# Deeper expert-slot ring placed in the input buffer, shared load semaphores per ring slot, and a paced output loop on GpSimd

A Trainium2 kernel in raw Bass, reviewed for correctness before it was run.

## The reference

~~~python
import numpy as np
import jax
import jax.numpy as jnp
def _softmax(x, axis=-1):
    return jax.nn.softmax(x, axis=axis)
def _gelu(x):
    return jax.nn.gelu(x, approximate=True)
def _silu(x):
    return jax.nn.silu(x)
def _sigmoid(x):
    return jax.nn.sigmoid(x)
def _layernorm(x, axis=-1, eps=1e-05):
    m = jnp.mean(x, axis=axis, keepdims=True)
    v = jnp.var(x, axis=axis, keepdims=True)
    return (x - m) / jnp.sqrt(v + eps)
def _scatter_add(tgt, idx, src, axis=0):
    return tgt.at[idx].add(src)
def _segment_sum(src, seg, n):
    return jax.ops.segment_sum(src, seg, n)
kernel_name = 'mk_adj_ffn_d1_adj_r2_e6e06a'
def setup_inputs(seed: int=0):
    np.random.seed(seed)
    _w = jnp.asarray
    def _rec_inputs():
        import jax
        import jax.numpy as jnp
        _gk = jax.random.key(seed)
        x = -0.0002928 + 1 * jax.random.normal(jax.random.fold_in(_gk, 1), (128, 64, 128), jnp.float32)
        _a = jax.random.bernoulli(jax.random.fold_in(_gk, 2), 0.125, (128, 64, 64))
        _a = jnp.logical_or(_a, jnp.swapaxes(_a, -1, -2))
        _a = jnp.logical_or(_a, jnp.eye(64, dtype=bool))
        _af = _a.astype(jnp.float32)
        _af = _af * jax.random.uniform(jax.random.fold_in(_gk, 3), (128, 64, 64), jnp.float32, 0.05, 1)
        adj = _af
        return (x, adj)
    x, adj = _rec_inputs()
    def _L0_gnn_setup():
        import jax, jax.numpy as jnp
        import numpy as np
        B, N, D, H = (8, 1024, 128, 512)
        RMS_EPS = 1e-06
        def _rmsnorm(h, w, eps=RMS_EPS):
            var = jnp.mean(jnp.square(h), axis=-1, keepdims=True)
            return h * jax.lax.rsqrt(var + eps) * w
        key = jax.random.key(seed)
        ks = jax.random.split(key, 5)
        x = jax.random.normal(ks[0], (B, N, D), dtype=jnp.float32)
        adjacency = jax.random.uniform(ks[1], (B, N, N), dtype=jnp.float32)
        epsilon = jnp.zeros((), dtype=jnp.float32)
        W1 = jax.random.normal(ks[2], (D, H), dtype=jnp.float32) * (1.0 / np.sqrt(D))
        b1 = jnp.zeros((H,), dtype=jnp.float32)
        rms_weight = jnp.ones((H,), dtype=jnp.float32)
        W2 = jax.random.normal(ks[3], (H, D), dtype=jnp.float32) * (1.0 / np.sqrt(H))
        b2 = jnp.zeros((D,), dtype=jnp.float32)
        return {'x': x, 'adjacency': adjacency, 'epsilon': epsilon, 'W1': W1, 'b1': b1, 'rms_weight': rms_weight, 'W2': W2, 'b2': b2}
    _L0_gnn_all = _L0_gnn_setup()
    _L0_gnn_in = {k: v for k, v in _L0_gnn_all.items() if k in ('epsilon', 'W1', 'b1', 'rms_weight', 'W2', 'b2')}
    del _L0_gnn_all
    def _L0_ffn_setup():
        import jax, jax.numpy as jnp
        import numpy as np
        TOP_K = 2
        key = jax.random.key(seed)
        ks = jax.random.split(key, 4)
        B, L, D, H, E = (8, 2048, 128, 512, 8)
        s = 0.02
        return {'x': jax.random.normal(ks[0], (B, L, D), jnp.float32), 'Wg': jax.random.normal(ks[1], (D, E), jnp.float32) * s, 'bg': jnp.zeros((E,), jnp.float32), 'W1': jax.random.normal(ks[2], (E, D, H), jnp.float32) * s, 'b1': jnp.zeros((E, H), jnp.float32), 'W2': jax.random.normal(ks[3], (E, H, D), jnp.float32) * s, 'b2': jnp.zeros((E, D), jnp.float32)}
    _L0_ffn_all = _L0_ffn_setup()
    _L0_ffn_in = {k: v for k, v in _L0_ffn_all.items() if k in ('Wg', 'bg', 'W1', 'b1', 'W2', 'b2')}
    del _L0_ffn_all
    return {'x': x, 'adj': adj, 'L0_gnn_epsilon': _L0_gnn_in['epsilon'], 'L0_gnn_W1': _L0_gnn_in['W1'], 'L0_gnn_b1': _L0_gnn_in['b1'], 'L0_gnn_rms_weight': _L0_gnn_in['rms_weight'], 'L0_gnn_W2': _L0_gnn_in['W2'], 'L0_gnn_b2': _L0_gnn_in['b2'], 'L0_ffn_Wg': _L0_ffn_in['Wg'], 'L0_ffn_bg': _L0_ffn_in['bg'], 'L0_ffn_W1': _L0_ffn_in['W1'], 'L0_ffn_b1': _L0_ffn_in['b1'], 'L0_ffn_W2': _L0_ffn_in['W2'], 'L0_ffn_b2': _L0_ffn_in['b2']}
def reference(x, adj, L0_gnn_epsilon, L0_gnn_W1, L0_gnn_b1, L0_gnn_rms_weight, L0_gnn_W2, L0_gnn_b2, L0_ffn_Wg, L0_ffn_bg, L0_ffn_W1, L0_ffn_b1, L0_ffn_W2, L0_ffn_b2):
    import jax
    import jax.numpy as jnp
    def _L0_gnn_ref(x, adjacency, epsilon, W1, b1, rms_weight, W2, b2):
        import jax, jax.numpy as jnp
        import numpy as np
        B, N, D, H = (8, 1024, 128, 512)
        RMS_EPS = 1e-06
        def _rmsnorm(h, w, eps=RMS_EPS):
            var = jnp.mean(jnp.square(h), axis=-1, keepdims=True)
            return h * jax.lax.rsqrt(var + eps) * w
        neighbor_sum = jnp.einsum('bnm,bmd->bnd', adjacency, x)
        agg = epsilon * x + neighbor_sum
        h = jnp.einsum('bnd,dh->bnh', agg, W1) + b1
        h = jax.nn.silu(_rmsnorm(h, rms_weight))
        out = jnp.einsum('bnh,hd->bnd', h, W2) + b2
        return out
    def _L0_ffn_ref(x, Wg, bg, W1, b1, W2, b2):
        import jax, jax.numpy as jnp
        import numpy as np
        TOP_K = 2
        B, L, D = x.shape
        E = W1.shape[0]
        xf = x.reshape(-1, D)
        gate_logits = xf @ Wg + bg
        top_w, top_i = jax.lax.top_k(gate_logits, TOP_K)
        top_w = jax.nn.softmax(top_w, axis=-1)
        w_dense = jnp.sum(jax.nn.one_hot(top_i, E, dtype=xf.dtype) * top_w[..., None], axis=1)
        out = jnp.zeros_like(xf)
        for e in range(E):
            h = jax.nn.gelu(xf @ W1[e] + b1[e], approximate=False)
            out = out + w_dense[:, e:e + 1] * (h @ W2[e] + b2[e])
        return out.reshape(B, L, D)
    x = x + _L0_gnn_ref(_layernorm(x, axis=-1), adj, L0_gnn_epsilon, L0_gnn_W1, L0_gnn_b1, L0_gnn_rms_weight, L0_gnn_W2, L0_gnn_b2)
    x = x + _L0_ffn_ref(_layernorm(x, axis=-1), L0_ffn_Wg, L0_ffn_bg, L0_ffn_W1, L0_ffn_b1, L0_ffn_W2, L0_ffn_b2)
    return x
_drawn_inputs = setup_inputs
def setup_inputs(seed=0):
    import zlib
    import numpy as np
    out = dict(_drawn_inputs(seed))
    spreads = {'L0_gnn_b1': (0.0, 0.295),
     'L0_gnn_rms_weight': (1.0, 0.2),
     'L0_gnn_b2': (0.0, 0.1),
     'L0_ffn_bg': (0.0, 0.1),
     'L0_ffn_b1': (0.0, 0.566),
     'L0_ffn_b2': (0.0, 0.1)}
    factors = {}
    for name, (base, spread) in spreads.items():
        noise = np.random.default_rng([zlib.crc32(name.encode()), seed]).standard_normal(out[name].shape)
        drawn = base * np.exp(spread * noise) if base else spread * noise
        out[name] = jnp.asarray(drawn.astype(out[name].dtype))
    for name, factor in factors.items():
        out[name] = (out[name] * factor).astype(out[name].dtype)
    return out
~~~

## The kernel before

This version passed the check below.

Parts that the change does not touch are left out, as marked.

~~~python
from contextlib import ExitStack
import numpy as np
import concourse.bass as bass
from concourse import mybir
F32 = mybir.dt.float32
BF16 = mybir.dt.bfloat16
I32 = mybir.dt.int32
U32 = mybir.dt.uint32
ALU = mybir.AluOpType
ACT = mybir.ActivationFunctionType
AX = mybir.AxisListType
P = 128
JT = 4
GROUP = JT * P
SLOTS = 128
TOP_K = 2
RING = 16
BLOCKS = 6
LN_EPS = 1e-5
RMS_EPS = 1e-6
EARLY_GROUPS = 12
SECOND_GROUPS = 4
STATS_FROM = 5
TOKEN, PLACE, WEIGHT, MEAN, RSTD, X2 = 0, 1, 2, 4, 5, 6
WID = X2 + P
FWD = WID + P
class Chain:
    def __init__(self, engine, sem):
        self.engine, self.sem, self.n = engine, sem, 0
    def link(self, instruction):
        self.n += 1
        instruction.then_inc(self.sem, 1)
        self.engine.wait_ge(self.sem, self.n)
def moe_gnn(nc, x, x_t, adj_t, epsilon, g_w1, g_b1, vectors, g_w2, g_b2, f_wg, f_bg, f_w1, f_w2, f_b2, out):
    T, D = out.shape
    H = g_w1.shape[1]
    E = f_wg.shape[1]
    NODES = 64
    C = H // P
    G = T // GROUP
    KE = TOP_K * E
    ZW = P + E
    PAY = X2 + ZW
    REGION = T + SLOTS
    DUMMY = E * REGION
    TILES = (T + E * (SLOTS - 1)) // SLOTS
    NT = TOP_K * TILES
    EARLY = (EARLY_GROUPS * GROUP - E * (SLOTS - 1)) // SLOTS
    SECONDS = (SECOND_GROUPS * GROUP - E * (SLOTS - 1)) // SLOTS
    BLOCK = 2 * C * P + C + P
    OB1, OB2, OW2 = C * P, C * P + C, C * P + C + P
    NV = vectors.shape[0]
    GRW, GB2, FB1 = 0, C, C + 1
    XT_RING, ADJ_RING = 4, 8
    AHEAD, LAG, TURNS, GELUS = 6, 2, 3, 4
    assert EARLY >= RING + KE and D == P and C == 4 and G > 8 and SLOTS == P
    with ExitStack() as ctx:
        def sb(name, shape, dt=F32):
            return ctx.enter_context(nc.sbuf_tensor(name, shape, dt))
        def sem(name):
            return ctx.enter_context(nc.semaphore(name))
        rows = [nc.dram_tensor(f"dispatched_rows{k}", (DUMMY + SLOTS, WID), F32).ap() for k in range(TOP_K)]
        forwarded = nc.dram_tensor("forwarded_rows", (DUMMY + SLOTS, FWD), F32).ap()
        rrms_rows = nc.dram_tensor("rrms_rows", (2, GROUP), F32).ap()
# ... lines 65 to 74 left out
        region_base = sb("region_base", [P, KE])
        pad_rows = sb("pad_rows", [P, FWD])
        eps_col = sb("eps_col", [P, 1])
        bg_all = sb("bg_all", [P, E])
# ... lines 79 to 90 left out
        w1b_t, w2_t = (spare[:, i * H:(i + 1) * H].rearrange("p (c d) -> p c d", c=C) for i in (3, 4))
        xs = sb("xs", [P, G * JT, P])
        xs_t = sb("xs_t", [P, XT_RING, GROUP])
        adj_in = sb("adj_in", [P, ADJ_RING, JT, NODES])
        adj_blocks = sb("adj_blocks", [P, 4, JT, P])
        stats1 = sb("stats1", [P, JT, 6])
# ... lines 97 to 103 left out
        xn_shift = sb("xn_shift", [P, 2, JT])
        agg = sb("agg", [P, 3, GROUP])
        prod = sb("prod", [P, GROUP])
        mean_sq0 = sb("mean_sq0", [P, JT])
        sum_sq = sb("sum_sq", [P, JT])
        rrms0 = sb("rrms0", [P, JT])
        agg_r = sb("agg_r", [P, 2, GROUP])
        hidden = sb("hidden", [P, C, GROUP])
        payload = sb("payload", [P, G * JT, PAY])
        scaled = sb("scaled", [P, JT, E])
# ... lines 114 to 131 left out
        taken_cum = sb("taken_cum", [P, KE])
        taken = sb("taken", [P, KE])
        taken_step = sb("taken_step", [P, KE])
        tile_first = sb("tile_first", [P, 1])
        first_row = sb("first_row", [P, TOP_K])
        skip = sb("skip", [P, KE])
        passed = sb("passed", [P, KE])
        skipped = sb("skipped", [P, KE])
        tile_expert = sb("tile_expert", [P, TOP_K])
        tile_row = sb("tile_row", [P, TOP_K])
        over = sb("over", [P, TOP_K])
        early_expert = sb("early_expert", [P, TOP_K], I32)
        early_row = sb("early_row", [P, TOP_K], I32)
        expert_tab = sb("expert_tab", [P, TOP_K], I32)
        row_tab = sb("row_tab", [P, TOP_K], I32)
        slot_rows = sb("slot_rows", [P, RING, FWD])
        slot_n = sb("slot_n", [P, AHEAD + 1, P])
        slot_t = sb("slot_t", [P, TURNS, SLOTS])
        gelu_t = adj_in[:].rearrange("p r j n -> p (r j n)").rearrange("p (t c s) -> p t c s", t=GELUS, c=C)
        y_bias = sb("y_bias", [P, 2, P])
        rrms_all = slot_rows[:, 8:12, :].rearrange("p r w -> p (r w)")[:, 0:GROUP]
        ps = ctx.enter_context(nc.psum_tensor("ps", [P, 8, 512], F32))
        H_BANKS, X2_BANK, AGG_BANK, QR_BANK, SM_BANK = 3, 3, 5, 6, 7
        PR, TO = 64, 192
        SPREAD_FROM = 3
        LAST_GATE, LAST_RANKS, LAST_FIRSTS = 9, 9, 11
        SECONDS_FROM = 3
        TURN_BANK, Y_BANK, FH_BANKS = 5, X2_BANK, 3
        x_loaded = [sem(f"x_loaded{g}") for g in range(G)]
        adj_loaded = [sem(f"adj_loaded{g}") for g in range(G)]
        xt_loaded = [sem(f"xt_loaded{g}") for g in range(G)]
        w1_loaded = sem("w1_loaded")
        b1_loaded = sem("b1_loaded")
        eps_loaded = sem("eps_loaded")
        gate_loaded = sem("gate_loaded")
        w2_loaded = sem("w2_loaded")
        experts_loaded = sem("experts_loaded")
        pool_consts = sem("pool_consts")
        setup_pe = sem("setup_pe")
        setup_act = sem("setup_act")
        setup_dve = sem("setup_dve")
        eps_ready = sem("eps_ready")
        clear_chain = sem("clear_chain")
        ln1_chain = sem("ln1_chain")
        var1_ready = sem("var1_ready")
        rstd_stored = sem("rstd_stored")
# ... lines 178 to 192 left out
        rrms_stored = sem("rrms_stored")
        rrms_spread = sem("rrms_spread")
        agg_r_ready = sem("agg_r_ready")
        h_done = sem("h_done")
# ... lines 197 to 213 left out
        table_chain = sem("table_chain")
        ends_ready = sem("ends_ready")
        padded = sem("padded")
        early_table_ready = sem("early_table_ready")
        tables_ready = sem("tables_ready")
        slots_loaded = [sem(f"slots_loaded{r}") for r in range(RING)]
        slots_normed = sem("slots_normed")
        slots_turned = sem("slots_turned")
        slots_copied = sem("slots_copied")
        block_ready = sem("block_ready")
        fh_done = sem("fh_done")
        gelu_ready = sem("gelu_ready")
        y_done = sem("y_done")
        y_chain = sem("y_chain")
        y_ready = sem("y_ready")
        added = [sem(f"added{r}") for r in range(RING)]
        prior_loaded = [sem(f"prior_loaded{i}") for i in range(SECONDS)]
        def q_bank(g):
            return 2 if g == 1 else QR_BANK
        def live(g):
            return 0 <= g < G
        def after(engine, semaphore, value):
            if value >= 1:
                engine.wait_ge(semaphore, value)
        def cols(g):
            return slice(g * JT, (g + 1) * JT)
        def rstd1_of(g):
            return rstd1[:, cols(g)] if g < STATS_FROM else powers[:, g - STATS_FROM + 1, 2, :]
        def mean_sq_of(g):
            return powers_in[:, g - 1, 0, :] if g else mean_sq0[:]
        def rrms_of(g, j):
# ... lines 245 to 256 left out
            if i < EARLY:
                place = early_row[i:i + 1, 0:1]
            elif i < TILES:
                place = row_tab[i - EARLY:i - EARLY + 1, 0:1]
            elif i < TILES + SECONDS:
                place = early_row[i - TILES:i - TILES + 1, 1:2]
            else:
                place = row_tab[i - TILES - SECONDS:i - TILES - SECONDS + 1, 1:2]
            return engine.value_load(place, min_val=0, max_val=DUMMY)
        block = ctx.enter_context(nc.Block())
        @block.sync
        def _(sp):
            def load_x(g):
                sp.dma_start(xs[:, cols(g), :], x[:, cols(g), :]).then_inc(x_loaded[g], 16)
            def load_adj(g):
                sp.dma_start(adj_in[:, g % ADJ_RING, :, :], adj_t[:, cols(g), :]).then_inc(adj_loaded[g], 16)
            def load_xt(g):
                sp.dma_start(xs_t[:, g % XT_RING, :],
                             x_t[:, g * GROUP:(g + 1) * GROUP]).then_inc(xt_loaded[g], 16)
            load_x(0)
            load_adj(0)
            sp.wait_ge(x_loaded[0], 16)
            for g in range(1, G):
                load_x(g)
                if g < ADJ_RING:
                    load_adj(g)
                if g == 1:
                    sp.dma_start(w2e[:, :, 0:P], g_w2.rearrange("(c p) d -> p c d", p=P)).then_inc(w2_loaded, 16)
                    sp.dma_start(bg_all[:], f_bg.to_broadcast([P, E])).then_inc(w2_loaded, 16)
                if g <= XT_RING:
                    load_xt(g - 1)
            for e in range(E):
                blk = experts[:, e * BLOCK:(e + 1) * BLOCK]
                sp.dma_start(blk[:, 0:H], f_w1[e]).then_inc(experts_loaded, 16)
                sp.dma_start(blk[:, OW2:BLOCK].rearrange("p (c d) -> p c d", c=C),
                             f_w2[e].rearrange("(c p) d -> p c d", p=P)).then_inc(experts_loaded, 16)
                sp.dma_start(blk[:, OB2:OB2 + P],
                             f_b2[e:e + 1, :].to_broadcast([P, P])).then_inc(experts_loaded, 16)
            def spread(g):
                sp.wait_ge(agg_r_ready, g)
                sp.wait_ge(rrms_raised, g)
                sp.dma_start(rrms_rows[g % 2].rearrange("(p j) -> p j", j=JT),
                             powers[:, g - 1, 0, :]).then_inc(rrms_stored, 16)
                sp.wait_ge(rrms_stored, 16 * (g - SPREAD_FROM + 1))
                sp.dma_start(rrms_all, rrms_rows[g % 2:g % 2 + 1, :].to_broadcast([P, GROUP])).then_inc(rrms_spread, 16)
            for g in range(XT_RING, G):
                if g + XT_RING < G:
                    sp.wait_ge(adj_ready, g + XT_RING - ADJ_RING + 1)
                    load_adj(g + XT_RING)
                sp.wait_ge(l2_done, g - XT_RING + 1)
                load_xt(g)
                if g - 2 >= SPREAD_FROM:
                    spread(g - 2)
            spread(G - 2)
            sp.wait_ge(pool_consts, 5)
            sp.dma_start(rows[0][DUMMY:DUMMY + SLOTS, :], pad_rows[:, 0:WID]).then_inc(padded, 16)
            sp.dma_start(forwarded[DUMMY:DUMMY + SLOTS, :], pad_rows[:]).then_inc(padded, 16)
            def pad(g):
                end = sp.value_load(region_end[0:1, g:g + 1], min_val=0, max_val=DUMMY - SLOTS)
                if g < E:
# ... lines 317 to 319 left out
            def load_slots(i):
                r = i % RING
                if i >= RING:
                    sp.wait_ge(added[r], 16 * (i // RING))
                first = row_of(sp, i)
                if i < TILES + SECONDS:
                    sp.dma_start(slot_rows[:, r, 0:WID],
                                 rows[i // TILES][bass.ds(first, SLOTS), :]).then_inc(slots_loaded[r], 16)
                else:
                    sp.dma_start(slot_rows[:, r, :],
                                 forwarded[bass.ds(first, SLOTS), :]).then_inc(slots_loaded[r], 16)
                return first
            def load_prior(i, first):
                sp.dma_start(slot_rows[:, i % RING, WID:FWD],
                             forwarded[bass.ds(first, SLOTS), WID:FWD]).then_inc(prior_loaded[i - TILES], 16)
            sp.wait_ge(early_table_ready, 1)
            sp.wait_ge(early_dispatched, 16 * JT * EARLY_GROUPS)
            for i in range(RING):
                if i < 4:
                    sp.wait_ge((h_done, h_done, prefix_done, l2_done)[i],
# ... lines 340 to 345 left out
                if i == 0:
                    spread(G - 1)
            for i in range(RING, EARLY):
                load_slots(i)
                if i == EARLY - 2 * E:
# ... lines 351 to 362 left out
            firsts = [load_slots(i) for i in range(TILES, TILES + SECONDS)]
            for i in range(TILES + SECONDS - RING, TILES):
                sp.wait_ge(added[i % RING], 16 * (i // RING + 1))
            for i in range(TILES, TILES + SECONDS, 2):
                load_slots(SECONDS + TILES + (i - TILES) // 2)
                load_prior(i, firsts[i - TILES])
                load_prior(i + 1, firsts[i + 1 - TILES])
            for i in range(TILES + SECONDS + SECONDS // 2, NT):
                load_slots(i)
            for r in range(RING):
                sp.wait_ge(added[r], 16 * len(range(r, NT, RING)))
        @block.gpsimd
        def _(pool):
# ... lines 376 to 390 left out
            def pow_ln1(g):
                pool.wait_ge(var1_ready, g + 1)
                pool.tensor_tensor(rstd1[:, cols(g)], var1[:, cols(g)], neg_half[:, 0:JT],
                                   ALU.pow).then_inc(rstd1_ready, 1)
            def pow_rms0():
# ... lines 396 to 406 left out
                pool.tensor_tensor(powers[:, s, 1:last, :], powers_in[:, s, 1:last, :],
                                   neg_half[:, 0:(last - 1) * JT].rearrange("p (a j) -> p a j", j=JT),
                                   ALU.pow).then_inc(powers_ready, 1)
            def dispatch(g, j, k):
                if k == 1:
                    signal = second_dispatched
                else:
                    signal = early_dispatched if g < EARLY_GROUPS else late_dispatched
                pool.wait_ge(rows_ready, g + 1)
                pool.wait_ge(rstd_stored, g + 1)
                pool.indirect_dma_start(
                    rows[k], bass.IndirectOffsetOnAxis(row_idx[:, g, j * TOP_K + k:j * TOP_K + k + 1], 0),
                    payload[:, g * JT + j, 0:WID], None).then_inc(signal, 16)
            def second(n):
                dispatch(n // JT, n % JT, 1)
            def write_tile(i):
                r = i % RING
                pool.wait_ge(y_ready, i + 1)
                if i < TILES:
                    place = bass.IndirectOffsetOnAxis(slot_rows[:, r, PLACE:PLACE + 1].bitcast(I32), 0)
                    pool.indirect_dma_start(forwarded, place, slot_rows[:, r, :], None, bounds_check=DUMMY - 1,
                                            oob_is_err=False).then_inc(added[r], 16)
                else:
                    token = bass.IndirectOffsetOnAxis(slot_rows[:, r, TOKEN:TOKEN + 1].bitcast(I32), 0)
                    pool.indirect_dma_start(out, token, slot_rows[:, r, WID:FWD], None, bounds_check=T - 1,
                                            oob_is_err=False).then_inc(added[r], 16)
            pow_ln1(0)
            pow_ln1(1)
            pool.iota(tile_no[:], [[1, 1]], base=0, channel_multiplier=1,
                      allow_small_or_imprecise_dtypes=True)
            pool.memset(pad_rows[:, TOKEN:PLACE + 1].bitcast(I32), DUMMY)
# ... lines 438 to 464 left out
                        pool.wait_ge(l2_done, s + 1)
                    else:
                        pool.wait_ge(fh_done, 5)
                    dispatch(s - 2, 2, 0)
                    if s + 1 < G:
                        pool.wait_ge(h_done, C * (s + 1) + 1)
                    else:
                        pool.wait_ge(fh_done, 1 if s < G else 6)
                    dispatch(s - 2, 3, 0)
            for i in range(NT):
                if LAST_FIRSTS <= i < LAST_FIRSTS + JT:
                    dispatch(G - 1, i - LAST_FIRSTS, 0)
                if 0 <= (i - RING) // 4 < SECOND_GROUPS * JT - (G - SECONDS_FROM) and i % 4 == RING % 4:
                    second(G - SECONDS_FROM + (i - RING) // 4)
                write_tile(i)
        @block.tensor
        def _(pe):
            def bank(b, first, width):
                return ps[:, b, first:first + width]
            def busy(count):
                for _ in range(count):
                    pe.matmul(bank(SM_BANK, 0, P), ones[:], ones[:], start=True, stop=True)
            def setup_w1_t():
                pe.wait_ge(setup_dve, 1)
                for c in range(C):
                    mm = pe.transpose(bank(1, c * P, P), w1b[:, c * P:(c + 1) * P], ident[:])
                mm.then_inc(setup_pe, 1)
            def setup_quad():
                pe.wait_ge(setup_act, 1)
                for c in range(C):
                    mm = pe.matmul(bank(2, 0, P), w1b_t[:, c, :], w1b_t[:, c, :],
# ... lines 496 to 513 left out
            def aggregate(g):
                pe.wait_ge(xn_ready, g + 1)
                pe.wait_ge(adj_ready, g + 1)
                after(pe, agg_copied, g)
                for j in range(JT):
                    mm = pe.matmul(bank(AGG_BANK, j * P, P), xn[:, g % 3, j, :], adj_blocks[:, g % 4, j, :],
                                   start=True, stop=True)
                mm.then_inc(agg_done, 1)
            def quadratic(g):
# ... lines 523 to 525 left out
                if g > SPREAD_FROM:
                    pe.wait_ge(ms_ready, g)
                pe.matmul(bank(q_bank(g), 0, GROUP), quad[:], agg[:, g % 3, :],
                          start=True, stop=True).then_inc(q_done, 1)
            def sum_squares(g):
# ... lines 531 to 534 left out
            def spread(g):
# ... lines 536 to 539 left out
                for j in range(JT):
                    mm = pe.transpose(bank(QR_BANK, j * P, P), rrms_of(g, j).to_broadcast([P, P]), ident[:])
                mm.then_inc(spread_done, 1)
            def first_layer(s, chunks):
                pe.wait_ge(agg_r_ready, s + 1)
                for c in chunks:
                    n = C * s + c
                    after(pe, hidden_ready, n - H_BANKS + 1)
                    if n == q_bank(1):
                        pe.wait_ge(ms_ready, 2)
                    pe.matmul(bank(n % H_BANKS, 0, GROUP), w1b[:, c * P:(c + 1) * P], agg_r[:, s % 2, :],
                              start=True, stop=True).then_inc(h_done, 1)
            def x2_part(j):
                return bank(X2_BANK + j % 2, j // 2 * ZW, ZW)
            def residual(s, j):
                pe.matmul(x2_part(j), xs_t[:, s % XT_RING, j * P:(j + 1) * P], ident_wg[:],
                          start=True, stop=False)
            def second_layer(s, j):
# ... lines 558 to 563 left out
            def prefix(g):
                pe.wait_ge(chosen_ready, g + 1)
                after(pe, prefix_used, g)
                ch = chosen[:, g % 2, :]
                W = JT * KE
# ... lines 569 to 597 left out
            for s in range(G):
# ... lines 599 to 605 left out
                pe.wait_ge(xt_biased, s + 1)
                after(pe, x2_ready, 2 * s)
                residual(s, 0)
                residual(s, 1)
# ... lines 610 to 627 left out
            def turn(i):
                pe.wait_ge(slots_normed, i + 1)
                after(pe, slots_copied, i - 1)
                pe.transpose(bank(TURN_BANK + i % 2, 0, P), slot_n[:, i % (AHEAD + 1), :], ident[:]).then_inc(slots_turned, 1)
            def layer1(i):
                pe.wait_ge(slots_copied, i + 1)
                pe.wait_ge(block_ready, i + 1)
                after(pe, gelu_ready, C * (i - FH_BANKS + 1))
                for c in range(C):
                    mm = pe.matmul(bank(i % FH_BANKS, c * SLOTS, SLOTS),
# ... lines 638 to 640 left out
            def layer2(i):
# ... lines 642 to 644 left out
                pe.wait_ge(gelu_ready, C * i + C)
                after(pe, y_chain, i - 1)
                if i == 0:
                    pe.wait_ge(x2_ready, 2 * G)
# ... lines 649 to 666 left out
        def _(act):
            act.dma_start(b1_row, g_b1).then_inc(b1_loaded, 16)
            act.dma_start(w1g, g_w1).then_inc(w1_loaded, 16)
            act.dma_start(eps_col[:], epsilon.to_broadcast([P, 1])).then_inc(eps_loaded, 16)
            act.wait_ge(pool_consts, 2)
            act.activation(table_warm[:], ones[:, 0:1], ACT.Silu)
# ... lines 673 to 678 left out
                act.wait_ge(setup_pe, 2)
                act.copy(spare[:, 3 * H:4 * H], ps[:, 1, :]).then_inc(setup_act, 1)
            def take_quad():
                act.wait_ge(setup_pe, 3)
                act.activation(quad[:], ps[:, 2, 0:P], ACT.Copy, scale=1.0 / H).then_inc(setup_act, 1)
            def turn_w2():
                act.wait_ge(setup_pe, 6)
                act.copy(spare[:, 4 * H:5 * H], ps[:, 3, :]).then_inc(setup_act, 1)
            def silu(s, c):
                act.wait_ge(h_done, C * s + c + 1)
                if c == 0:
                    after(act, l2_done, s)
                act.activation(hidden[:, c, :], ps[:, (C * s + c) % H_BANKS, :], ACT.Silu,
                               scale=vec_cols[:, GRW + c:GRW + c + 1]).then_inc(hidden_ready, 1)
            def bias_xt(g):
                act.wait_ge(xt_loaded[g], 16)
                act.activation(xs_t[:, g % XT_RING, :], xs_t[:, g % XT_RING, :], ACT.Identity,
                               bias=vec_cols[:, GB2:GB2 + 1]).then_inc(xt_biased, 1)
            def take_x2(g):
                act.wait_ge(l2_done, g + 1)
                for h in range(2):
                    act.copy(payload[:, g * JT + h:(g + 1) * JT:2, X2:PAY],
                             ps[:, X2_BANK + h, 0:2 * ZW].rearrange("p (j w) -> p j w", j=2)).then_inc(x2_ready, 1)
            def tanh(g):
                act.wait_ge(gap_ready, g + 1)
                act.wait_ge(powers_ready, g + 1)
                act.copy(payload[:, cols(g), RSTD], powers[:, g + 1, 1, :]).then_inc(rstd_stored, 1)
                act.activation(half_tanh[:, cols(g)], gap[:, cols(g)], ACT.Tanh, scale=0.5).then_inc(tanh_ready, 1)
            def copy_agg(g):
                act.wait_ge(agg_done, g + 1)
                after(act, agg_r_ready, g - 2)
                act.activation(agg[:, g % 3, :], ps[:, AGG_BANK, :], ACT.Identity,
                               bias=ones[:, 0:1]).then_inc(agg_copied, 1)
            def norm1(g):
                act.wait_ge(shift_ready, g + 1)
                after(act, xn_ready, g)
                after(act, agg_done, g - 2)
                for j in range(JT):
                    m = act.activation(xn[:, g % 3, j, :], xs[:, g * JT + j, :], ACT.Identity,
                                       bias=xn_shift[:, g % 2, j:j + 1], scale=rstd1_of(g)[:, j:j + 1])
                m.then_inc(xn_ready, 1)
# ... lines 720 to 745 left out
            def copy_slots(i):
                act.wait_ge(slots_turned, i + 1)
                after(act, fh_done, i - TURNS + 1)
                act.copy(slot_t[:, i % TURNS, :], ps[:, TURN_BANK + i % 2, 0:SLOTS]).then_inc(slots_copied, 1)
            def gelu(i):
                after(act, y_done, i - GELUS + 1)
                act.wait_ge(fh_done, i + 1)
                for c in range(C):
# ... lines 754 to 765 left out
        def _(dve):
# ... lines 767 to 772 left out
            def stats1_of(g):
                dve.wait_ge(x_loaded[g], 16)
                for j in range(JT):
                    m = dve.bn_stats(stats1[:, j, :], xs[:, g * JT + j, :])
                ln1.link(m)
                for j in range(JT):
                    m = dve.bn_aggr(mv1[:, g * JT + j, :], stats1[:, j, :])
                ln1.link(m)
                var = var1[:, cols(g)] if g < STATS_FROM else powers_in[:, g - STATS_FROM + 1, 2, :]
                dve.tensor_scalar(var, mv1[:, cols(g), 1], LN_EPS, None, ALU.add).then_inc(var1_ready, 1)
            def norm1(g):
                if g < STATS_FROM:
                    dve.wait_ge(rstd1_ready, g + 1)
                else:
                    dve.wait_ge(powers_ready, g - STATS_FROM + 1)
                after(dve, xn_ready, g - 1)
                dve.scalar_tensor_tensor(xn_shift[:, g % 2, :], mv1[:, cols(g), 0], -1.0, rstd1_of(g),
                                         ALU.mult, ALU.mult).then_inc(shift_ready, 1)
            def place_adj(g):
                dve.wait_ge(adj_loaded[g], 16)
                after(dve, agg_done, g - 3)
                for h in range(P // NODES):
                    half = slice(h * NODES, (h + 1) * NODES)
                    m = dve.tensor_tensor(
                        adj_blocks[half, g % 4, :, half], adj_in[half, g % ADJ_RING, :, :],
                        eps_ident[half, half].rearrange("p (a n) -> p a n", a=1).to_broadcast([NODES, JT, NODES]),
                        ALU.add)
                m.then_inc(adj_ready, 1)
            def product(g):
                dve.wait_ge(q_done, g + 1)
                after(dve, ms_done, g)
                dve.tensor_tensor(prod[:], agg[:, g % 3, :], ps[:, q_bank(g), :], ALU.mult).then_inc(prod_ready, 1)
            def mean_square(g):
                dve.wait_ge(ms_done, g + 1)
                squares.link(dve.tensor_reduce(sum_sq[:], ps[:, q_bank(g), :].rearrange("p (j d) -> p j d", j=JT),
                                               AX.X, ALU.add))
                dve.tensor_scalar(mean_sq_of(g), sum_sq[:], RMS_EPS, RMS_EPS,
                                  ALU.add, ALU.max).then_inc(ms_ready, 1)
            def scale_agg(g):
                after(dve, h_done, C * (g - 1))
                if g < SPREAD_FROM:
                    dve.wait_ge(spread_done, g + 1)
                    dve.tensor_tensor(agg_r[:, g % 2, :], agg[:, g % 3, :], ps[:, QR_BANK, :],
                                      ALU.mult).then_inc(agg_r_ready, 1)
                else:
                    dve.wait_ge(rrms_spread, 16 * (g - SPREAD_FROM + 1))
                    dve.tensor_tensor(agg_r[:, g % 2, :].rearrange("p (j q) -> p j q", j=JT),
                                      agg[:, g % 3, :].rearrange("p (j q) -> p j q", j=JT),
                                      rrms_all.rearrange("p (q j) -> p j q", j=JT),
                                      ALU.mult).then_inc(agg_r_ready, 1)
            def stats2_of(g):
                dve.wait_ge(x2_ready, 2 * (g + 1))
                for j in range(JT):
                    m = dve.bn_stats(stats2[:, j, :], payload[:, g * JT + j, X2:X2 + P])
                ln2.link(m)
            def moments2_of(g):
                mine = payload[:, cols(g), :]
                for j in range(JT):
                    m = dve.bn_aggr(payload[:, g * JT + j, MEAN:RSTD + 1], stats2[:, j, :])
                ln2.link(m)
                dve.tensor_scalar(powers_in[:, g + 1, 1, :], mine[:, :, RSTD], LN_EPS, None,
                                  ALU.add).then_inc(var2_ready, 1)
            def gate_scores(g):
                dve.wait_ge(powers_ready, g + 1)
                rstd2 = powers[:, g + 1, 1, :].rearrange("p (j a) -> p j a", a=1)
                gate.link(dve.tensor_tensor(scaled[:], payload[:, cols(g), X2 + P:PAY],
                                            rstd2.to_broadcast([P, JT, E]), ALU.mult))
                gate.link(dve.tensor_tensor(logits[:], scaled[:],
                                            bg_all[:].rearrange("p (a e) -> p a e", a=1).to_broadcast([P, JT, E]),
                                            ALU.add))
            def gate_top(g):
# ... lines 844 to 850 left out
            def gate_choice(g):
                dve.tensor_tensor(gap[:, cols(g)], top_vals[:, :, 0], top_vals[:, :, 1],
                                  ALU.subtract).then_inc(gap_ready, 1)
                gate.link(dve.tensor_copy(top_no[:], top_idx[:, :, 0:TOP_K]))
                after(dve, prefix_done, g - 1)
                for k in range(TOP_K):
                    m = dve.tensor_tensor(
                        chosen[:, g % 2, :].rearrange("p (j k e) -> p j k e", j=JT, k=TOP_K)[:, :, k, :],
                        top_no[:, :, k:k + 1].to_broadcast([P, JT, E]),
                        expert_no[:].rearrange("p (a e) -> p a e", a=1).to_broadcast([P, JT, E]),
                        ALU.is_equal)
                m.then_inc(chosen_ready, 1)
            def rank_rows(g):
                dve.wait_ge(prefix_done, g + 1)
                ranks.link(dve.tensor_tensor(
                    row_cand[:], ps[:, SM_BANK, PR:PR + JT * KE].rearrange("p (j g) -> p j g", j=JT),
                    next_row[:].rearrange("p (a g) -> p a g", a=1).to_broadcast([P, JT, KE]), ALU.add))
                dve.tensor_tensor(next_row[:], next_row[:], ps[:, SM_BANK, TO:TO + KE],
                                  ALU.add).then_inc(prefix_used, 1)
                ranks.link(dve.tensor_tensor(
                    row_cand[:], row_cand[:], chosen[:, g % 2, :].rearrange("p (j g) -> p j g", j=JT), ALU.mult))
            def place_rows(g):
# ... lines 873 to 875 left out
                for k in range(TOP_K):
                    dve.tensor_scalar(payload[:, cols(g), WEIGHT + k], half_tanh[:, cols(g)], 0.5 - k, 0.5,
                                      ALU.mult, ALU.add)
                dve.tensor_copy(payload[:, cols(g), PLACE].bitcast(I32),
                                row_f[:].rearrange("p (j k) -> p j k", k=TOP_K)[:, :, 1])
                dve.tensor_copy(row_idx[:, g, :], row_f[:]).then_inc(rows_ready, 1)
# ... lines 882 to 925 left out
            def early_table_2():
# ... lines 927 to 939 left out
                tables.link(dve.scalar_tensor_tensor(first_row[:], by_choice(taken)[:, :, 0], float(SLOTS),
                                                     tile_first[:].to_broadcast([P, TOP_K]), ALU.mult, ALU.add))
                dve.wait_ge(experts_loaded, 16 * 3 * E)
                dve.tensor_copy(experts[:].rearrange("p (e w) -> p e w", e=E)[:, :, OB1:OB1 + C],
# ... lines 944 to 977 left out
            def copy_block(i, at):
                after(dve, y_done, i - BLOCKS + 1)
                dve.tensor_copy(block_w[:, i % BLOCKS, :], experts[:, bass.ds(at, OW2)]).then_inc(block_ready, 1)
            def norm_slots(i):
                dve.wait_ge(slots_loaded[i % RING], 16 * (i // RING + 1))
                after(dve, slots_turned, i - AHEAD)
                row = slot_rows[:, i % RING, :]
                dve.tensor_scalar(slot_n[:, i % (AHEAD + 1), :], row[:, X2:WID], row[:, MEAN:MEAN + 1], row[:, RSTD:RSTD + 1],
                                  ALU.subtract, ALU.mult).then_inc(slots_normed, 1)
# ... lines 987 to 1067 left out
            def close_first(i):
                dve.wait_ge(y_chain, i + 1)
                row = slot_rows[:, i % RING, :]
                dve.scalar_tensor_tensor(row[:, WID:FWD], y_bias[:, i % 2, :], row[:, WEIGHT:WEIGHT + 1],
                                         row[:, X2:WID], ALU.mult, ALU.add).then_inc(y_ready, 1)
            def close_second(i):
                row = slot_rows[:, i % RING, :]
                dve.wait_ge(y_chain, i + 1)
                if i < TILES + SECONDS:
                    dve.wait_ge(prior_loaded[i - TILES], 16)
                dve.scalar_tensor_tensor(row[:, WID:FWD], row[:, X2:WID], row[:, WEIGHT + 1:WEIGHT + 2],
                                         row[:, WID:FWD], ALU.mult, ALU.add).then_inc(y_ready, 1)
            for i in range(4, AHEAD):
                norm_slots(i)
# ... lines 1082 to 1086 left out
            for i in range(NT):
                if i < TILES:
                    add_bias(i, y_bias[:, i % 2, :])
                else:
                    add_bias(i, slot_rows[:, i % RING, X2:WID])
                if i + AHEAD < NT:
                    norm_slots(i + AHEAD)
# ... lines 1094 to 1134 left out
_IN = ["x", "x_t", "adj_t", "epsilon", "g_w1", "g_b1", "vectors", "g_w2", "g_b2", "f_wg", "f_bg", "f_w1", "f_w2",
       "f_b2"]
def kernel(x, adj, L0_gnn_epsilon, L0_gnn_W1, L0_gnn_b1, L0_gnn_rms_weight, L0_gnn_W2, L0_gnn_b2,
# ... lines 1138 to 1140 left out
    B, N, D = x.shape
    E = L0_ffn_Wg.shape[1]
    given = {
        "x": np.asarray(x).reshape(-1, P, D).transpose(1, 0, 2),
        "x_t": np.asarray(x).reshape(B * N, D).T,
        "adj_t": np.asarray(adj).transpose(0, 2, 1).reshape(-1, P, N).transpose(1, 0, 2),
        "epsilon": np.asarray(L0_gnn_epsilon).reshape(1, 1),
# ... lines 1148 to 1161 left out
    for name in _IN:
        a = np.ascontiguousarray(given[name])
        arrays[f"in_{name}"] = a
        args.append(nc.dram_tensor(f"in_{name}", a.shape, mybir.dt.from_np(a.dtype), kind="ExternalInput").ap())
    out = nc.dram_tensor("out_y", (B * N, D), F32, kind="ExternalOutput").ap()
# ... lines 1167 to 1170 left out
~~~

## The change

The change lets the expert phase prefetch further by growing the slot ring from 16 to 24 entries, and it places the ring in `xs`, whose rows are dead once the first layernorm has read them. `rrms_all` gets its own buffer, because its former home in the ring moves. The adjacency and transposed-input loads use one semaphore per ring slot instead of one per group, which pays for the extra `slots_loaded` and `added` semaphores. A small chained memset after each output tile spaces the scatters that GpSimd issues.

~~~diff
--- before.py
+++ after.py
@@ -13,14 +13,15 @@
 JT = 4
 GROUP = JT * P
 SLOTS = 128
 TOP_K = 2
-RING = 16
+RING = 24
 BLOCKS = 6
 LN_EPS = 1e-5
 RMS_EPS = 1e-6
 EARLY_GROUPS = 12
 SECOND_GROUPS = 4
+PAUSE = 320
 STATS_FROM = 5
 TOKEN, PLACE, WEIGHT, MEAN, RSTD, X2 = 0, 1, 2, 4, 5, 6
 WID = X2 + P
 FWD = WID + P
@@ -143,24 +144,25 @@
         early_expert = sb("early_expert", [P, TOP_K], I32)
         early_row = sb("early_row", [P, TOP_K], I32)
         expert_tab = sb("expert_tab", [P, TOP_K], I32)
         row_tab = sb("row_tab", [P, TOP_K], I32)
-        slot_rows = sb("slot_rows", [P, RING, FWD])
+        slot_rows = xs[:].rearrange("p t d -> p (t d)")[:, 0:RING * FWD].rearrange("p (r w) -> p r w", r=RING)
+        pause_row = sb("pause_row", [1, PAUSE])
         slot_n = sb("slot_n", [P, AHEAD + 1, P])
         slot_t = sb("slot_t", [P, TURNS, SLOTS])
         gelu_t = adj_in[:].rearrange("p r j n -> p (r j n)").rearrange("p (t c s) -> p t c s", t=GELUS, c=C)
         y_bias = sb("y_bias", [P, 2, P])
-        rrms_all = slot_rows[:, 8:12, :].rearrange("p r w -> p (r w)")[:, 0:GROUP]
+        rrms_all = sb("rrms_all", [P, GROUP])
         ps = ctx.enter_context(nc.psum_tensor("ps", [P, 8, 512], F32))
         H_BANKS, X2_BANK, AGG_BANK, QR_BANK, SM_BANK = 3, 3, 5, 6, 7
         PR, TO = 64, 192
         SPREAD_FROM = 3
         LAST_GATE, LAST_RANKS, LAST_FIRSTS = 9, 9, 11
         SECONDS_FROM = 3
         TURN_BANK, Y_BANK, FH_BANKS = 5, X2_BANK, 3
         x_loaded = [sem(f"x_loaded{g}") for g in range(G)]
-        adj_loaded = [sem(f"adj_loaded{g}") for g in range(G)]
-        xt_loaded = [sem(f"xt_loaded{g}") for g in range(G)]
+        adj_loaded = [sem(f"adj_loaded{r}") for r in range(ADJ_RING)]
+        xt_loaded = [sem(f"xt_loaded{r}") for r in range(XT_RING)]
         w1_loaded = sem("w1_loaded")
         b1_loaded = sem("b1_loaded")
         eps_loaded = sem("eps_loaded")
         gate_loaded = sem("gate_loaded")
@@ -225,8 +227,9 @@
         gelu_ready = sem("gelu_ready")
         y_done = sem("y_done")
         y_chain = sem("y_chain")
         y_ready = sem("y_ready")
+        paused = sem("paused")
         added = [sem(f"added{r}") for r in range(RING)]
         prior_loaded = [sem(f"prior_loaded{i}") for i in range(SECONDS)]
         def q_bank(g):
             return 2 if g == 1 else QR_BANK
@@ -268,12 +271,12 @@
         def _(sp):
             def load_x(g):
                 sp.dma_start(xs[:, cols(g), :], x[:, cols(g), :]).then_inc(x_loaded[g], 16)
             def load_adj(g):
-                sp.dma_start(adj_in[:, g % ADJ_RING, :, :], adj_t[:, cols(g), :]).then_inc(adj_loaded[g], 16)
+                sp.dma_start(adj_in[:, g % ADJ_RING, :, :], adj_t[:, cols(g), :]).then_inc(adj_loaded[g % ADJ_RING], 16)
             def load_xt(g):
                 sp.dma_start(xs_t[:, g % XT_RING, :],
-                             x_t[:, g * GROUP:(g + 1) * GROUP]).then_inc(xt_loaded[g], 16)
+                             x_t[:, g * GROUP:(g + 1) * GROUP]).then_inc(xt_loaded[g % XT_RING], 16)
             load_x(0)
             load_adj(0)
             sp.wait_ge(x_loaded[0], 16)
             for g in range(1, G):
@@ -297,9 +300,9 @@
                 sp.wait_ge(rrms_raised, g)
                 sp.dma_start(rrms_rows[g % 2].rearrange("(p j) -> p j", j=JT),
                              powers[:, g - 1, 0, :]).then_inc(rrms_stored, 16)
                 sp.wait_ge(rrms_stored, 16 * (g - SPREAD_FROM + 1))
-                sp.dma_start(rrms_all, rrms_rows[g % 2:g % 2 + 1, :].to_broadcast([P, GROUP])).then_inc(rrms_spread, 16)
+                sp.dma_start(rrms_all[:], rrms_rows[g % 2:g % 2 + 1, :].to_broadcast([P, GROUP])).then_inc(rrms_spread, 16)
             for g in range(XT_RING, G):
                 if g + XT_RING < G:
                     sp.wait_ge(adj_ready, g + XT_RING - ADJ_RING + 1)
                     load_adj(g + XT_RING)
@@ -418,8 +421,11 @@
                     rows[k], bass.IndirectOffsetOnAxis(row_idx[:, g, j * TOP_K + k:j * TOP_K + k + 1], 0),
                     payload[:, g * JT + j, 0:WID], None).then_inc(signal, 16)
             def second(n):
                 dispatch(n // JT, n % JT, 1)
+            def pause(i):
+                after(pool, paused, i)
+                pool.memset(pause_row[:], 0.0).then_inc(paused, 1)
             def write_tile(i):
                 r = i % RING
                 pool.wait_ge(y_ready, i + 1)
                 if i < TILES:
@@ -476,8 +482,9 @@
                     dispatch(G - 1, i - LAST_FIRSTS, 0)
                 if 0 <= (i - RING) // 4 < SECOND_GROUPS * JT - (G - SECONDS_FROM) and i % 4 == RING % 4:
                     second(G - SECONDS_FROM + (i - RING) // 4)
                 write_tile(i)
+                pause(i)
         @block.tensor
         def _(pe):
             def bank(b, first, width):
                 return ps[:, b, first:first + width]
@@ -690,9 +697,9 @@
                     after(act, l2_done, s)
                 act.activation(hidden[:, c, :], ps[:, (C * s + c) % H_BANKS, :], ACT.Silu,
                                scale=vec_cols[:, GRW + c:GRW + c + 1]).then_inc(hidden_ready, 1)
             def bias_xt(g):
-                act.wait_ge(xt_loaded[g], 16)
+                act.wait_ge(xt_loaded[g % XT_RING], 16 * (g // XT_RING + 1))
                 act.activation(xs_t[:, g % XT_RING, :], xs_t[:, g % XT_RING, :], ACT.Identity,
                                bias=vec_cols[:, GB2:GB2 + 1]).then_inc(xt_biased, 1)
             def take_x2(g):
                 act.wait_ge(l2_done, g + 1)
@@ -788,9 +795,9 @@
                 after(dve, xn_ready, g - 1)
                 dve.scalar_tensor_tensor(xn_shift[:, g % 2, :], mv1[:, cols(g), 0], -1.0, rstd1_of(g),
                                          ALU.mult, ALU.mult).then_inc(shift_ready, 1)
             def place_adj(g):
-                dve.wait_ge(adj_loaded[g], 16)
+                dve.wait_ge(adj_loaded[g % ADJ_RING], 16 * (g // ADJ_RING + 1))
                 after(dve, agg_done, g - 3)
                 for h in range(P // NODES):
                     half = slice(h * NODES, (h + 1) * NODES)
                     m = dve.tensor_tensor(
@@ -817,9 +824,9 @@
                 else:
                     dve.wait_ge(rrms_spread, 16 * (g - SPREAD_FROM + 1))
                     dve.tensor_tensor(agg_r[:, g % 2, :].rearrange("p (j q) -> p j q", j=JT),
                                       agg[:, g % 3, :].rearrange("p (j q) -> p j q", j=JT),
-                                      rrms_all.rearrange("p (q j) -> p j q", j=JT),
+                                      rrms_all[:].rearrange("p (q j) -> p j q", j=JT),
                                       ALU.mult).then_inc(agg_r_ready, 1)
             def stats2_of(g):
                 dve.wait_ge(x2_ready, 2 * (g + 1))
                 for j in range(JT):
~~~

## The check

The check is the build for the chip, then a run in the instruction-level simulator with its race detector on. The run must end, and the outputs must be finite and agree with the reference within bounds. The ways it can end:

A. it passes
B. a data race: two accesses to the same memory (SBUF, PSUM or DRAM) that nothing orders, a PSUM bank conflict among them
C. a semaphore race: a wait that different increments can meet, or an increment or clear that is not ordered with a wait and can change what the wait sees
D. deadlock or hang: instructions wait on each other for ever, whether the build finds the cycle, the simulator stops, or the run times out
E. NaN or inf turns up in an output or on the way
F. wrong values: finite, but they differ from the reference by more than the check allows
G. a read of memory that was never written or still holds another tile's data, or an access out of bounds
H. the build refuses the kernel: no space, an operand or instruction that the hardware rules do not allow, or a check of the builder such as low-precision accumulation
I. the chip stops the program with an error

## The review, before the run

Sizes: T = 8192, G = 16, E = 8, KE = 16, TILES = 71, NT = 142, EARLY = 40, SECONDS = 8, FWD = 262.

**`slot_rows` over `xs` (least trusted).** The ring takes 24·262 = 6288 of the 8192 floats per partition. At 512 floats per group, it covers groups 0–11 and the first 144 floats of group 12.
- The visible readers of `xs` are `stats1_of` on DVE and `norm1` on ACT. The residual uses `xs_t`.
- Slots 0–22 end at 6026, inside group 11. SP loads them only after `sp.wait_ge(early_dispatched, 16 * JT * EARLY_GROUPS)`. Those scatters depend on `rows_ready` for group 11, and so on every earlier read of groups 0–11.
- Slot 23 spans 6026..6288 and enters group 12. SP runs `spread(G - 1)` at `i == 0`, which waits `agg_r_ready >= 15`, so `scale_agg(14)` is finished. That follows aggregation of group 14, and so `norm1(12)` and its statistics. Slot 23 loads later on the same queue, so it is ordered.
- The `x` loads were waited on through `x_loaded[g]` before those reads, so the second write to these bytes is also ordered.

**`rrms_all`.** It now has its own storage. `spread(g)` waits `agg_r_ready >= g`, so the previous reader is done before the overwrite. Both visible uses were updated.

**`adj_loaded[r]`.** Loads m and m−8 share a semaphore. `load_adj(m)` waits `adj_ready >= m-7`, so `place_adj(m-8)` has passed its wait before new increments can start. The wait values 16 and 32 match one load per lap.

**`xt_loaded[r]`.** `load_xt(g)` waits `l2_done >= g-3`. That is behind `residual(g-4)`, behind `xt_biased`, behind ACT's wait on the earlier load. Values 16·(g//4+1) are right, up to 64.

**Ring reuse.** `load_slots(i)` waits `added[r] >= 16*(i//24)`, so the scatter of tile i−24 has landed. Each lap adds 16 to `slots_loaded[r]`, and DVE waits 16·(i//24+1).

**First pass to second pass.** `load_slots(71..78)` waits for tiles 47–54, and the explicit loop covers 79−24 = 55 through 70. Together these are 24 consecutive tiles, so every `forwarded` scatter is complete before it is read. Slots 79–82 need tiles 55–58, already done. The final loop counts with `range(r, NT, RING)`.

**Deadlock.**
- The assert holds exactly: 40 >= 24 + 16. The `i == EARLY - 2 * E` step is i = 24, still inside `range(RING, EARLY)`.
- The same 25 slots as before are loaded at that step, so DVE can run to step 18 before needing slot 25.
- Second-choice dispatches 13–15 move from tiles 16, 20, 24 to 24, 28, 32. Reaching tile 32 needs slots up to about 38, all within the early 40. The elided SP wait on `second_dispatched` would have to fall between slots 30 and 38 to matter, which is unlikely because its data is first read at tile 71.
- Tile 70 needs slot 76 normalised, and SP loads 71–78 before it waits for tile 70.

**Pause.** Memset i waits `paused >= i`, so writes to `pause_row` are ordered. Nothing reads it, and the wait needs only earlier work on the same engine.

**Resources.** Semaphores change by −8 −12 +8 +8 +1 = −3. SBUF loses 16768 bytes per partition and gains 2048 + 1280, so it shrinks.

**Shapes and uninitialised reads.** 6288 splits as 24×262, and the view has unit step inside a row. First-pass rows load 0:WID and `close_first` fills WID:FWD before the scatter reads the whole row. Numerics, dtypes and PSUM banks are untouched.

The residual risk is an elided late reader of `xs`, or an elided wait tied to the old ring depth.

A 88%, B 5%, C 1%, D 3%, E 0.5%, F 1%, G 0.5%, H 0.8%, I 0.2%.

Forecast: A.

## The result

The version passed the check. It also gave the right result on a Trainium2 chip.

## An earlier try

An earlier version of this change failed with a data race:

~~~text
RaceCondition: Single-core race (core 0)
WRITE(pause_row) without proper synchronization with prior op WRITE(pause_row) which is Pool instruction #129, but this WRITE is only synchronized with Pool instructions through #119.
Prior Instruction I-3191 :  PL Memset wait:S[y_ready]>=1 out=[dt.float32@pause_row_set:[[320, 1], [1, 320]]] mode=Const constant=0 
Current Instruction I-3196 :  PL Memset wait:S[y_ready]>=2 out=[dt.float32@pause_row_set:[[320, 1], [1, 320]]] mode=Const constant=0 
~~~

From that version to this one:

~~~diff
--- before.py
+++ after.py
@@ -222,18 +222,19 @@
         slots_normed = sem("slots_normed")
         slots_turned = sem("slots_turned")
         slots_copied = sem("slots_copied")
         block_ready = sem("block_ready")
         fh_done = sem("fh_done")
         gelu_ready = sem("gelu_ready")
         y_done = sem("y_done")
         y_chain = sem("y_chain")
         y_ready = sem("y_ready")
+        paused = sem("paused")
         added = [sem(f"added{r}") for r in range(RING)]
         prior_loaded = [sem(f"prior_loaded{i}") for i in range(SECONDS)]
         def q_bank(g):
             return 2 if g == 1 else QR_BANK
         def live(g):
             return 0 <= g < G
         def after(engine, semaphore, value):
             if value >= 1:
                 engine.wait_ge(semaphore, value)
@@ -415,24 +416,24 @@
                 else:
                     signal = early_dispatched if g < EARLY_GROUPS else late_dispatched
                 pool.wait_ge(rows_ready, g + 1)
                 pool.wait_ge(rstd_stored, g + 1)
                 pool.indirect_dma_start(
                     rows[k], bass.IndirectOffsetOnAxis(row_idx[:, g, j * TOP_K + k:j * TOP_K + k + 1], 0),
                     payload[:, g * JT + j, 0:WID], None).then_inc(signal, 16)
             def second(n):
                 dispatch(n // JT, n % JT, 1)
-            def pause():
-                pool.memset(pause_row[:], 0.0)
+            def pause(i):
+                after(pool, paused, i)
+                pool.memset(pause_row[:], 0.0).then_inc(paused, 1)
             def write_tile(i):
                 r = i % RING
                 pool.wait_ge(y_ready, i + 1)
-                pause()
                 if i < TILES:
                     place = bass.IndirectOffsetOnAxis(slot_rows[:, r, PLACE:PLACE + 1].bitcast(I32), 0)
                     pool.indirect_dma_start(forwarded, place, slot_rows[:, r, :], None, bounds_check=DUMMY - 1,
                                             oob_is_err=False).then_inc(added[r], 16)
                 else:
                     token = bass.IndirectOffsetOnAxis(slot_rows[:, r, TOKEN:TOKEN + 1].bitcast(I32), 0)
                     pool.indirect_dma_start(out, token, slot_rows[:, r, WID:FWD], None, bounds_check=T - 1,
                                             oob_is_err=False).then_inc(added[r], 16)
             pow_ln1(0)
@@ -476,18 +477,19 @@
                     else:
                         pool.wait_ge(fh_done, 1 if s < G else 6)
                     dispatch(s - 2, 3, 0)
             for i in range(NT):
                 if LAST_FIRSTS <= i < LAST_FIRSTS + JT:
                     dispatch(G - 1, i - LAST_FIRSTS, 0)
                 if 0 <= (i - RING) // 4 < SECOND_GROUPS * JT - (G - SECONDS_FROM) and i % 4 == RING % 4:
                     second(G - SECONDS_FROM + (i - RING) // 4)
                 write_tile(i)
+                pause(i)
         @block.tensor
         def _(pe):
             def bank(b, first, width):
                 return ps[:, b, first:first + width]
             def busy(count):
                 for _ in range(count):
                     pe.matmul(bank(SM_BANK, 0, P), ones[:], ones[:], start=True, stop=True)
             def setup_w1_t():
                 pe.wait_ge(setup_dve, 1)
~~~

## Which parts matter

Each of these was run through the same check:

- the change without its part at lines 272 to 301 (from `sp.dma_start(adj_in[:, g % ADJ_RING, :, :], adj_t[:, cols(g), :]).then`) of the kernel before: was refused by the build ("IndexError: list index out of range /   line 1174, in kernel: moe_gnn(nc, *args, out) /   line 270, in moe_gnn: @block.sync")
- the change without its part at lines 694 to 821 (from `act.wait_ge(xt_loaded[g], 16)`) of the kernel before: was refused by the build ("IndexError: list index out of range /   line 1174, in kernel: moe_gnn(nc, *args, out) /   line 673, in moe_gnn: @block.scalar")

## Why

**The paced memset.** Here a run of an earlier version decides. The earlier try issued `pool.memset(pause_row[:], 0.0)` with no semaphore of its own. The race detector refused it because the second memset "is only synchronized with Pool instructions through #119", while the first one is #129. The printed waits, `S[y_ready]>=1` and `S[y_ready]>=2`, count another engine's work and say nothing about the first memset.

The passing version has `after(pool, paused, i)` and `.then_inc(paused, 1)`. Memset i therefore waits for exactly i earlier completions. Trip 0 needs no wait, and `paused` ends at 142, which is NT. The call also moved behind the scatter, but the message names missing synchronisation, which only the semaphore supplies. The move alone was not run.

**The ring inside `xs`.** 24 rows of 262 floats take 6288 of 8192 floats per partition. Groups 0 to 11 end at 6144.
- Slots 0 to 22 end at 6026. They load after `sp.wait_ge(early_dispatched, 16 * JT * EARLY_GROUPS)`, and those scatters hang on `rows_ready` of group 11.
- Slot 23 runs from 6026 to 6288 and reaches into group 12. It is ordered by `spread(G - 1)`, which SP executes in trip 0. That waits `agg_r_ready` at 15, so `scale_agg(14)` has run. PE's `aggregate(14)` therefore passed `xn_ready` at 15, a count that includes `norm1(12)`.

A larger RING would fail the assert `EARLY >= RING + KE`, which holds at exactly 40 here.

**`rrms_all`.** Left in slots 8 to 11 of the moved ring, it would cover floats 2096 to 2608 of `xs`, which are rows of groups 4 and 5. `spread(3)` waits for `agg_r_ready` at 3, `rrms_raised` at 3 and its own store, after `adj_ready` at 2 and `l2_done` at 2 in the same trip, and no visible line puts `norm1(5)` before that. The separate `sb("rrms_all", [P, GROUP])` removes the overlap. The slip was not run.

**Shared load semaphores.** `load_adj(m)` for m of 8 or more follows `sp.wait_ge(adj_ready, g + XT_RING - ADJ_RING + 1)`, which is `adj_ready` at m−7. So `place_adj(m-8)` is past its own wait, and only one load per semaphore is in flight. The waits are 16 and 32. For `xt_loaded`, `load_xt(g)` waits `l2_done` at g−3, behind `residual(g-4)` and `xt_biased`, and the waits climb to 64.

The two runs with a part left out show that the lists and their users must change together.
- Without the SP part, `load_adj(8)` in trip g = 4 indexes a list of eight, and the build stops in `@block.sync`.
- Without the consumer part, `bias_xt(4)` indexes a list of four, and the build stops in `@block.scalar`.

They test indices, not wait values. A wait left at 16 on a shared semaphore would let `place_adj(8)` through on load 0's count (not run).

**First pass to second pass.** SP waits for tiles 47 to 54 through `load_slots(71..78)` and for 55 to 70 in the explicit loop. All is written in terms of RING, so 24 consecutive tiles are covered.

**Not settled.** No run removed the `rrms_all` part or the ring placement alone. Whether 24 rows would have fitted in their own buffer, and whether the semaphores would have run out without sharing, was not run.

## On a chip

This version also gave the right result on a Trainium2 chip, which the result states, but one right run does not exercise every DMA timing. The Trainium skill's page "DMA: Bandwidth & Descriptors" says that two DMAs in flight on one semaphore can meet a wait early. By the waits in the code, only one load per `adj_loaded` or `xt_loaded` semaphore is in flight here.

## The review in hindsight

The forecast was right. The steps that carried it were concrete: the arithmetic that puts slot 23 in group 12 with the `spread(G - 1)` wait that covers it, and the sentence "Memset i waits `paused >= i`, so writes to `pause_row` are ordered." The second names the wait that the earlier try, which the detector refused, did not have.

Two weaknesses are real. The pause got two sentences, although same-engine ordering on GpSimd is where the earlier try failed. The review did not say why the wait is needed at all, or that program order would not do. For slots 0 to 22 it jumped from `rows_ready` to "every earlier read of groups 0–11" without writing out the chain through `x2_ready`, `l2_done`, `agg_r_ready`, `agg_done` and `xn_ready`. The conclusion holds, but a reader could not check it from that sentence.

The wait on `second_dispatched` was called "unlikely" to matter. That was a guess over elided lines, and it was marked as one by the residual risk at the end.

## What to carry to other kernels

To pass this check, a repeated GpSimd write to one scratch buffer needs a wait that covers the earlier write's completion, or an explicit drain, even if nobody reads the buffer; the earlier try was refused for lack of either, and the Trainium skill's page "GPSIMD Engine Reference" says an instruction's completion does not hold back the next Pool instruction. When per-item semaphores become per-slot, change the list, the producer and the consumer together, and show that one load at a time is in flight on each slot. When a ring moves onto dead storage, compute where its last slot ends and find the wait that covers that slot, not the average one.
